# A change to a kernel

A Trainium2 kernel in Tile for eight cores. Each change is traced through the code before it is run; then its result is given, and at the end why.

## The inputs

From the reference program:

~~~python
kernel_name = 'mk_seq_postln_d1_jaxref_r4_7eecaf'
~~~

The reference program's inputs, by name, type and shape, before any split over the cores:

~~~text
L0_attn_x: bfloat16 [16, 512, 256]
L0_attn_qkv_w: bfloat16 [256, 768]
L0_attn_qkv_b: bfloat16 [768]
L0_attn_rq_w: bfloat16 [256, 64]
L0_attn_rq_b: bfloat16 [64]
L0_attn_rkv_w: bfloat16 [256, 128]
L0_attn_rkv_b: bfloat16 [128]
L0_attn_rout_w: bfloat16 [64, 256]
L0_attn_rout_b: bfloat16 [256]
L0_attn_out_w: bfloat16 [256, 256]
L0_attn_out_b: bfloat16 [256]
L0_attn_gl_w: bfloat16 [16, 1]
L0_attn_gr_w: bfloat16 [16, 1]
L0_ffn_w_up: bfloat16 [1024, 256]
L0_ffn_w_down: bfloat16 [256, 1024]
~~~

## The kernel

This version passes the check below. Parts that the changes do not touch are left out, as marked.

~~~python
import numpy as np
import ml_dtypes
from concourse import bass, mybir
from concourse.libnrt import ArmIdentity, get_dma_mask_from_physical
from concourse.kernels.custom_comms.operand import DstId, remote_transfer
BF = mybir.dt.bfloat16
F32 = mybir.dt.float32
ACTF = mybir.ActivationFunctionType
OP = mybir.AluOpType
AX = mybir.AxisListType
ENG = mybir.EngineType
FORCE = False
PIECES = [(0, 0, 256), (0, 256, 256)] + [(1, 128 * m, 128) for m in range(4)]
def input_shard_spec():
    return {"L0_attn_x": (("core_a", "core_b", "hbm"), None, None)}
def _consts():
    bf = ml_dtypes.bfloat16
    p = np.arange(128)
    a = p[:, None]
    r = p[None, :]
    c = {}
    c["ident"] = np.eye(128)
    c["pool"] = (a // 8 == np.arange(16)[None, :])
    c["own"] = a < r
    prev = (a >= r) & ~((a == 0) & (r == 0))
    c["prev"] = prev
    c["blk"] = (a // 16 == r // 16)
    tok = np.arange(512)[None, :]
    c["lm"] = ((a % 64) < tok // 8)
    NEG = -1e30
    first = np.concatenate([np.zeros((128, 128), bool), (a < r).T], axis=1)
    rest = np.concatenate([prev.T, (a < r).T], axis=1)
    c["rm"] = np.where(np.concatenate([first, rest, rest, rest], axis=1), 0.0, NEG)
    lr = [np.tile(np.arange(64)[None, :] < (128 * n + a) // 8, (1, 2)) for n in range(4)]
    c["lrm"] = np.where(np.concatenate(lr, axis=1), 0.0, NEG)
    off, arrs, o = {}, [], 0
    for k, v in c.items():
        off[k] = (o, o + v.shape[1])
        o += v.shape[1]
        arrs.append(v.astype(np.float32))
    bfarr = np.concatenate(arrs, axis=1).astype(bf)
    km = (a // 16 == np.arange(8)[None, :]).astype(np.float32)
    sm = np.zeros((128, 4, 20), np.float32)
    sm[0, 0, :16] = 1
    sm[:8, 0, 16:] = 1
    sm = sm.reshape(128, 80)
    misc = np.zeros((128, 8), np.float32)
    misc[:, 0] = -0.5
    misc[:, 1] = 0.5
    misc[:, 2] = 1e-5
    misc[:, 3] = -16.0
    fparr = np.concatenate([km, sm, 1.0 - sm, misc, np.ones((128, 128))], axis=1).astype(np.float32)
    return bfarr, off, fparr
# ... lines 54 to 60 left out
def _arrivals(arm):
# ... lines 62 to 66 left out
    return n
def _bcast(ap, n, pos):
    l = [list(e) for e in ap.ap]
    l.insert(pos, [0, n])
    return bass.AP(ap.tensor, ap.offset, l)
def kernel(tc, ins, outs):
# ... lines 73 to 78 left out
    V, S, G, T = nc.vector, nc.scalar, nc.gpsimd, nc.tensor
    from contextlib import ExitStack
    with ExitStack() as es:
        cpool = es.enter_context(tc.sbuf_pool(name="cst", bufs=1))
        wk = es.enter_context(tc.sbuf_pool(name="wk", bufs=2))
        psS = es.enter_context(tc.psum_pool(name="psS", bufs=2))
        psA = es.enter_context(tc.psum_pool(name="psA", bufs=1))
        psG = es.enter_context(tc.psum_pool(name="psG", bufs=3))
        dpool = es.enter_context(tc.tile_pool(name="land", bufs=1, space=bass.MemoryType.DRAM))
        land = [dpool.tile([8, PIECES[i][2], 256], BF, name=f"ld{i}") for i in range(6)]
        ov = out.rearrange("(r b) s d -> b r s d", b=2)
        def ct(shape, dt, name):
            return cpool.tile(shape, dt, name=name)
# ... lines 92 to 103 left out
        def W(k, v):
            return cb[:, off[k][0]:off[k][1]]
# ... lines 106 to 114 left out
        S.activation(out=wrm[:, 0:1], in_=zz[:, 0:1], func=ACTF.Exp)
        wps = psA.tile([128, 512], F32, name="wps", tag="A")
# ... lines 117 to 141 left out
        ident = W("ident", 0)
# ... lines 143 to 149 left out
        misc = cf[:, 168:176]
        ones_f = cf[:, 176:304]
        xT = [ct([128, 2, 512], BF, f"xT{b}") for b in range(2)]
# ... lines 153 to 160 left out
        rvb = ct([128, 2, 2, 34], BF, "rvb")
        dens = ct([128, 8, 20], F32, "dens")
        lo = ct([128, 8, 384], BF, "lo")
        lT = [ct([128, 3, 512], BF, f"lT{b}") for b in range(2)]
        uT = [ct([128, 2, 512], BF, f"uT{b}") for b in range(2)]
        bc = ct([128, 8], F32, "bc")
        for t in range(2):
            V.tensor_copy(out=kmk[0][t][:, :, 0:128], in_=_bcast(zz[:, 0:128], 8, 1))
        V.tensor_copy(out=kmk[1][0][:], in_=_bcast(zz[:], 8, 1))
        G.memset(rvb[:], 0.0)
        for jj in range(2):
# ... lines 172 to 184 left out
        def kmk_dma(b, t, q):
            for j in range(8):
                q[j % len(q)].dma_start(out=kmk[b][t][16 * j:16 * j + 16, j, 128:640], in_=kT[b][16 * j:16 * j + 16, t, :])
        def f_x(b):
            for k in range(2):
                px = psG.tile([128, 512], BF, name="px", tag="G")
# ... lines 191 to 193 left out
        def f_bias():
            pb = psG.tile([128, 8], BF, name="pbc", tag="G")
            T.transpose(pb[:], brow[:], ident[0:8, 0:8])
            V.tensor_copy(out=bc[:, 0:6], in_=pb[:, 0:6])
        def f_k(b, t, eng):
            pk = psG.tile([128, 512], F32, name="pk", tag="G")
# ... lines 200 to 207 left out
        def f_q(b, t):
            pq = psG.tile([128, 512], F32, name="pq", tag="G")
# ... lines 210 to 218 left out
        def f_v(b, ms):
            for m in ms:
                pv = psG.tile([128, 256], F32, name="pv", tag="G")
# ... lines 222 to 225 left out
        def f_pool(b):
            pp = psG.tile([128, 2, 64], F32, name="pp", tag="G")
# ... lines 228 to 231 left out
        def f_rq(b):
            pr = psG.tile([128, 512], F32, name="pr", tag="G")
# ... lines 234 to 236 left out
        def f_rk(b):
            prk = psG.tile([128, 128], F32, name="prk", tag="G")
# ... lines 239 to 251 left out
        def lat_scores(b):
            pls = []
            for p in range(2):
                pz = psG.tile([128, 512], F32, name="pz", tag="G")
                T.matmul(pz[:], lhsT=rkb[:, b, p, :], rhs=rqT[:, b, :], start=True, stop=True)
                pl = wk.tile([128, 512], BF, name=f"pl{p}")
                S.activation(out=pl[:], in_=pz[:], func=ACTF.Exp, scale=0.25)
                V.tensor_tensor(out=pl[:], in0=pl[:], in1=lm, op=OP.mult)
                pls.append(pl)
            return pls
        def scores(b, n, t, prev):
            ps = psS.tile([128, 1024], F32, name="ps", tag="S")
            c = 128 * n + (0 if prev else 128)
            for j in range(8):
                T.matmul(ps[:, 128 * j:128 * j + 128], lhsT=kmk[b][t][:, j, c:c + 128], rhs=qT[b][:, t, 128 * n:128 * n + 128], start=True, stop=True)
            pt = wk.tile([128, 1024], BF, name="pt", bufs=6)
            S.activation(out=pt[:], in_=ps[:], func=ACTF.Exp, bias=misc[:, 3:4], scale=0.25)
            pm = pt[:].rearrange("p (h r) -> p h r", h=8)
            if not prev and t == 1 and n in (0, 2, 3):
                G.affine_select(out=pm, in_=pm, pattern=[[0, 8], [1, 128]], base=-1, channel_multiplier=-1, compare_op=OP.is_ge, fill=0.0)
            elif prev:
                G.affine_select(out=pm, in_=pm, pattern=[[0, 8], [-128, 128]], base=-1, channel_multiplier=129, compare_op=OP.is_ge, fill=0.0)
            else:
                V.tensor_tensor(out=pm, in0=pm, in1=_bcast(own_m, 8, 1), op=OP.mult)
            return pt
        def av(b, n, t, tiles, pa):
# ... lines 278 to 283 left out
        def finish_block(b, n, pls, pa):
            for p in range(2):
                T.matmul(pa[:, 272 + 34 * p:306 + 34 * p], lhsT=pls[p][:, 128 * n:128 * n + 128], rhs=rvb[:, b, p, :], start=True, stop=True)
            hp = tc.high_priority(400)
            hp.__enter__()
            pav = pa[:, 0:340].rearrange("p (h e) -> p h e", e=17)
            dn = dens[:, 4 * b + n, :]
            V.tensor_tensor(out=dn, in0=pav[:, :, 16], in1=smask[:, n, :], op=OP.add)
            rc = wk.tile([128, 20], F32, name="rc")
            V.reciprocal(out=rc[:], in_=dn)
            V.tensor_tensor(out=lo[:, 4 * b + n, 0:320].rearrange("p (h e) -> p h e", e=16), in0=pav[:, :, 0:16], in1=_bcast(rc[:], 16, 2), op=OP.mult)
            hp.__exit__(None, None, None)
        pls = {}
        pend = []
        pas = {}
        def flush():
            b, n, t, tiles = pend.pop(0)
            if t == 0:
                pas[b, n] = psA.tile([128, 512], F32, name="pa", tag="A")
            av(b, n, t, tiles, pas[b, n])
            if t == 1:
                finish_block(b, n, pls[b], pas[b, n])
        def step(b, n, t, fl=1):
            tiles = [scores(b, n, t, False)]
            if n > 0:
                tiles.append(scores(b, n, t, True))
            pend.append((b, n, t, tiles))
            for _ in range(fl):
                flush()
        def flag(bs):
            w = 80 * len(bs)
            d = dens[:, 4 * bs[0]:4 * bs[0] + 4 * len(bs), :].rearrange("p m h -> p (m h)")
            hp = tc.high_priority(400)
            hp.__enter__()
            c1 = wk.tile([128, 160], BF, name="c1")
            V.tensor_scalar(out=c1[:, 0:w], in0=d, scalar1=1e-30, scalar2=None, op0=OP.is_ge)
            c2 = wk.tile([128, 160], BF, name="c2")
            V.scalar_tensor_tensor(out=c2[:, 0:w], in0=d, scalar=1e30, in1=c1[:, 0:w], op0=OP.is_le, op1=OP.mult)
            hp.__exit__(None, None, None)
            return c2, w
        def load_flag(c2, w):
            pf = psG.tile([1, 160], F32, name="pf", tag="G")
            T.matmul(pf[:, 0:w], lhsT=ones_b[:], rhs=c2[:, 0:w], start=True, stop=True)
            fi = wk.tile([1, 1], mybir.dt.int32, name="fi")
            with nc.allow_low_precision("exact count"):
                V.tensor_reduce(out=fi[:], in_=pf[:, 0:w], axis=AX.X, op=OP.add)
            return fi, 128 * w
        def safe_attention(b):
            rm = W("rm", 0).rearrange("p (n c) -> p n c", n=4)
            lrm = W("lrm", 0).rearrange("p (n c) -> p n c", n=4)
            with tc.For_i(0, 4, 1) as n:
                q0 = bass.ds(n * 128, 128)
                pa = psG.tile([128, 512], F32, name="spa", tag="G")
                for u in range(10):
                    lat = u >= 8
                    t, jp = u // 4, u % 4
                    w = 64 if lat else 256
                    ps = psG.tile([128, 2, w], F32, name="sps", tag="G")
                    if lat:
                        T.matmul(ps[:].rearrange("p a c -> p (a c)"), lhsT=rqT[:, b, q0], rhs=rkb[:, b, u - 8, :], start=True, stop=True)
                        madd = lrm[:, bass.ds(n, 1), :].rearrange("p o (a c) -> p (o a) c", a=2)
                    else:
                        for i in range(2):
                            T.matmul(ps[:, i, :], lhsT=qT[b][:, t, q0], rhs=kmk[b][t][:, 2 * jp + i, bass.ds(n * 128, 256)], start=True, stop=True)
                        madd = _bcast(rm[:, bass.ds(n, 1), :].rearrange("p o c -> p (o c)"), 2, 1)
                    sm = wk.tile([128, 2, w], F32, name=f"sm{w}", bufs=1)
                    V.scalar_tensor_tensor(out=sm[:], in0=ps[:], scalar=0.25, in1=madd, op0=OP.mult, op1=OP.add)
                    mx = wk.tile([128, 2], F32, name="mx", bufs=1)
                    V.tensor_reduce(out=mx[:], in_=sm[:], axis=AX.X, op=OP.max)
                    V.tensor_scalar(out=mx[:], in0=mx[:], scalar1=-1.0, scalar2=None, op0=OP.mult)
                    sp = wk.tile([128, 2, w], BF, name=f"sp{w}", bufs=1)
                    for i in range(2):
                        S.activation(out=sp[:, i, :], in_=sm[:, i, :], func=ACTF.Exp, bias=mx[:, i:i + 1], scale=1.0)
                    nt = w // 64
                    pt = psG.tile([128, 4, 128], BF, name="spt", tag="G")
                    flat = sp[:].rearrange("p a c -> p (a c)")
                    nt = w * 2 // 128
                    for i in range(nt):
                        T.transpose(pt[:, i, :], flat[:, 128 * i:128 * i + 128], ident)
                    st = wk.tile([128, 4, 128], BF, name="sst", bufs=1)
                    V.tensor_copy(out=st[:, 0:nt, :], in_=pt[:, 0:nt, :])
                    if lat:
                        p = u - 8
                        T.matmul(pa[:, 272 + 34 * p:306 + 34 * p], lhsT=st[:, 0, :], rhs=rvb[:, b, p, :], start=True, stop=True)
                    else:
                        for i in range(2):
                            h = 8 * t + 2 * jp + i
                            for k in range(2):
                                T.matmul(pa[:, 17 * h:17 * h + 17], lhsT=st[:, 2 * i + k, :],
                                         rhs=vF[b][:, bass.ds(n + k, 1), 17 * h:17 * h + 17].rearrange("p o e -> p (o e)"), start=k == 0, stop=k == 1)
                pav = pa[:, 0:340].rearrange("p (h e) -> p h e", e=17)
                rc = wk.tile([128, 20], F32, name="src", bufs=1)
                V.reciprocal(out=rc[:], in_=pav[:, :, 16])
                V.tensor_tensor(out=rc[:], in0=rc[:], in1=nsmask[:, bass.ds(n, 1), :].rearrange("p o h -> p (o h)"), op=OP.mult)
                V.tensor_tensor(out=lo[:, bass.ds(n + 4 * b, 1), 0:320].rearrange("p o (h e) -> p (o h) e", e=16), in0=pav[:, :, 0:16], in1=_bcast(rc[:], 16, 2), op=OP.mult)
        def guard(bs, flagged, after=ACTF.Exp):
            fi, full = flagged
            r = nc.values_load(fi[0:1, 0:1], min_val=0, max_val=full)
            with tc.If(r < (1000000 if FORCE else full), preferred_fallthrough_block=False):
                for b in bs:
                    safe_attention(b)
                if after != ACTF.Exp:
                    S.activation(out=wrm[:, 1:2], in_=zz[:, 0:1], func=after)
        glb = ct([128, 128], BF, "glb")
        grb = ct([128, 128], BF, "grb")
        rwT = ct([128, 2, 128], BF, "rwT")
        RG = ct([128, 256], BF, "RG")
        RW = ct([128, 256], BF, "RW")
        nwr = ct([128, 256], BF, "nwr")
        woh = ct([128, 2, 256], BF, "woh")
        ones_b = ct([128, 1], BF, "onesb")
        V.memset(ones_b[:], 1.0)
        def gate_weights():
            pt_ = psG.tile([128, 260], BF, name="prt", tag="G")
# ... lines 398 to 407 left out
            pg = psG.tile([128, 512], F32, name="pg", tag="G")
# ... lines 409 to 415 left out
        wuT = ct([128, 2, 1024], BF, "wuT")
        wdT = ct([128, 8, 256], BF, "wdT")
        def ternary(src, which):
            sc = wk.tile([128, 2048], BF, name=f"sc{which}", bufs=1)
            ab = wk.tile([128, 1], F32, name="ab")
            S.activation(out=sc[:], in_=src[:], func=ACTF.Abs, accum_out=ab[:])
            yield
            pb = psG.tile([128, 1], F32, name="pb", tag="G")
            T.matmul(pb[:], lhsT=ones_f, rhs=ab[:], start=True, stop=True)
            th = wk.tile([128, 2], F32, name="th")
            V.tensor_scalar(out=th[:, 0:1], in0=pb[:], scalar1=0.5 / 262144.0, scalar2=None, op0=OP.mult)
            V.tensor_scalar(out=th[:, 1:2], in0=pb[:], scalar1=-0.5 / 262144.0, scalar2=None, op0=OP.mult)
            ng = wk.tile([128, 2048], BF, name=f"ng{which}", bufs=1)
# ... lines 429 to 435 left out
            for hf in range(2):
                pw = psG.tile([128, 1024], BF, name="pw", tag="G")
# ... lines 438 to 441 left out
                else:
                    for f4 in range(4):
                        ft = 4 * hf + f4
                        for dt in range(2):
                            T.transpose(pw[:, 256 * f4 + 128 * dt:256 * f4 + 128 * dt + 128], ng[:, 1024 * dt + 128 * ft:1024 * dt + 128 * ft + 128], ident)
                    V.tensor_copy(out=wdT[:, 4 * hf:4 * hf + 4, :], in_=pw[:].rearrange("p (f d) -> p f d", f=4))
                yield
        xn = ct([128, 2, 4, 256], BF, "xn")
        xnT = [[ct([128, 2, 256], BF, f"xnT{b}{mp}") for mp in range(2)] for b in range(2)]
        t1s = ct([128, 8], F32, "t1s")
        e2s = ct([128, 8], F32, "e2s")
        def gate(b):
            for n in range(4):
                ptr = psG.tile([128, 384], BF, name="ptr", tag="G")
                for t in range(3):
                    T.transpose(ptr[:, 128 * t:128 * t + 128], lo[:, 4 * b + n, 128 * t:128 * t + 128], ident)
                V.tensor_copy(out=lT[b][:, :, 128 * n:128 * n + 128], in_=ptr[:].rearrange("p (t c) -> p t c", t=3))
                if n % 2:
                    yield
            for t in range(2):
                pz = psG.tile([128, 512], F32, name="pgz", tag="G")
                T.matmul(pz[:], lhsT=glb[:], rhs=lT[b][:, t, :], start=True, stop=False)
                T.matmul(pz[:], lhsT=RG[:, 128 * t:128 * t + 128], rhs=lT[b][:, 2, :], start=False, stop=True)
                th = wk.tile([128, 512], BF, name="gth")
                S.activation(out=th[:], in_=pz[:], func=ACTF.Tanh, scale=0.5)
                pr = psG.tile([128, 512], F32, name="pgr", tag="G")
                T.matmul(pr[:], lhsT=ident, rhs=lT[b][:, t, :], start=True, stop=False)
                T.matmul(pr[:], lhsT=nwr[:, 128 * t:128 * t + 128], rhs=lT[b][:, 2, :], start=False, stop=True)
                V.scalar_tensor_tensor(out=uT[b][:, t, :], in0=th[:], scalar=1.0, in1=pr[:], op0=OP.add, op1=OP.mult)
                yield
        def ln1(b, mp):
            hp = tc.high_priority(300)
            hp.__enter__()
            po = psG.tile([128, 2, 256], F32, name="po", tag="G")
            mv = wk.tile([128, 2, 2], F32, name="mv")
            c = slice(4 * b + 2 * mp, 4 * b + 2 * mp + 2)
            for i in range(2):
                m = 2 * mp + i
                sl = slice(128 * m, 128 * m + 128)
                for t in range(2):
                    T.matmul(po[:, i, :], lhsT=uT[b][:, t, sl], rhs=woh[:, t, :], start=t == 0, stop=False)
                T.matmul(po[:, i, :], lhsT=lT[b][:, 2, sl], rhs=RW[:], start=False, stop=False)
                for k in range(2):
                    T.matmul(po[:, i, 128 * k:128 * k + 128], lhsT=xT[b][:, k, sl], rhs=ident, start=False, stop=k == 1)
            for i in range(2):
                st = wk.tile([128, 6], F32, name="st")
                V.bn_stats(out=st[:], in_=po[:, i, :])
                V.bn_aggr(out=mv[:, i, :], in_=st[:])
            vv = wk.tile([128, 2, 2], F32, name="vv")
            V.tensor_tensor(out=vv[:], in0=_bcast(mv[:, :, 1], 2, 2), in1=_bcast(misc[:, 2:6:3], 2, 1), op=OP.add)
            rs = wk.tile([128, 2, 2], F32, name="rs")
            G.tensor_tensor(out=rs[:], in0=vv[:], in1=_bcast(misc[:, 0:2], 2, 1), op=OP.pow)
            t1 = t1s[:, c]
            V.tensor_tensor(out=t1, in0=rs[:, :, 0], in1=rs[:, :, 1], op=OP.mult)
            V.tensor_scalar(out=t1, in0=t1, scalar1=1e-8, scalar2=None, op0=OP.add)
            V.reciprocal(out=t1, in_=t1)
            s2 = wk.tile([128, 2], F32, name="s2")
            V.tensor_tensor(out=s2[:], in0=rs[:, :, 0], in1=t1, op=OP.mult)
            nb = wk.tile([128, 2], F32, name="nb")
            V.scalar_tensor_tensor(out=nb[:, 0:1], in0=mv[:, 0, 0:1], scalar=-1.0, in1=s2[:, 0:1], op0=OP.mult, op1=OP.mult)
            V.scalar_tensor_tensor(out=e2s[:, c], in0=t1, scalar=1e-5, in1=t1, op0=OP.mult, op1=OP.mult)
            if b == 0:
                V.tensor_scalar(out=xn[:, b, 2 * mp, :], in0=po[:, 0, :], scalar1=mv[:, 0, 0:1], scalar2=s2[:, 0:1], op0=OP.subtract, op1=OP.mult)
            else:
                S.activation(out=xn[:, b, 2 * mp, :], in_=po[:, 0, :], func=ACTF.Identity, bias=nb[:, 0:1], scale=s2[:, 0:1])
            V.tensor_scalar(out=xn[:, b, 2 * mp + 1, :], in0=po[:, 1, :], scalar1=mv[:, 1, 0:1], scalar2=s2[:, 1:2], op0=OP.subtract, op1=OP.mult)
            hp.__exit__(None, None, None)
            yield
        def xnorm_t(b, mp):
            xnp = psG.tile([128, 2, 2, 128], BF, name="xnp", tag="G")
            for i in range(2):
                for k in range(2):
                    T.transpose(xnp[:, k, i, :], xn[:, b, 2 * mp + i, 128 * k:128 * k + 128], ident)
            V.tensor_copy(out=xnT[b][mp][:].rearrange("p k (i c) -> p k i c", i=2), in_=xnp[:])
            yield
        hT = [[[ct([128, 4, 256], BF, f"hT{b}{mp}{q}") for q in range(2)] for mp in range(2)] for b in range(2)]
        h2 = [[[ct([128, 4, 256], BF, f"h2{b}{mp}{q}") for q in range(2)] for mp in range(2)] for b in range(2)]
        om = [ct([128, PIECES[i][2] // 128, 256], BF, f"om{i}") for i in range(6)]
        def up(b, mp):
            for q in range(2):
                ph = psS.tile([128, 4, 256], F32, name="ph", tag="S")
                for i in range(4):
                    ft = 4 * q + i
                    for k in range(2):
                        T.matmul(ph[:, i, :], lhsT=wuT[:, k, 128 * ft:128 * ft + 128], rhs=xnT[b][mp][:, k, :], start=k == 0, stop=k == 1)
                hh = hT[b][mp][q]
                S.activation(out=hh[:], in_=ph[:], func=ACTF.Gelu)
                eng = G if b == 0 and q == 0 else V
                eng.tensor_tensor(out=h2[b][mp][q][:], in0=hh[:], in1=hh[:], op=OP.mult)
                yield
        def down(b, mp):
            c = slice(4 * b + 2 * mp, 4 * b + 2 * mp + 2)
            pss = psG.tile([128, 2], F32, name="pss", tag="G")
            pds = psS.tile([128, 2, 512], F32, name="pds", tag="S")
            ri = wk.tile([128, 2], F32, name="ri")
            mv = wk.tile([128, 2, 2], F32, name="mw")
            y = wk.tile([128, 2, 256], F32, name="y")
            rs = wk.tile([128, 2], F32, name="rt")
            for mm in range(2):
                for ft in range(8):
                    T.matmul(pss[:, mm:mm + 1], lhsT=h2[b][mp][ft // 4][:, ft % 4, 128 * mm:128 * mm + 128], rhs=ones_b[:], start=ft == 0, stop=ft == 7)
            for i in range(2):
                sl = slice(128 * i, 128 * i + 128)
                for ft in range(8):
                    T.matmul(pds[:, i, 0:256], lhsT=hT[b][mp][ft // 4][:, ft % 4, sl], rhs=wdT[:, ft, :], start=ft == 0, stop=ft == 7)
            yield
            if b == 0:
                V.tensor_scalar(out=ri[:], in0=pss[:], scalar1=1.0 / 1024.0, scalar2=None, op0=OP.mult)
                G.tensor_tensor(out=ri[:], in0=ri[:], in1=_bcast(misc[:, 1], 2, 1), op=OP.pow)
            else:
                S.activation(out=ri[:], in_=pss[:], func=ACTF.Sqrt, scale=1.0 / 1024.0)
            V.tensor_scalar(out=ri[:], in0=ri[:], scalar1=1e-8, scalar2=None, op0=OP.add)
            V.reciprocal(out=ri[:], in_=ri[:])
            V.tensor_tensor(out=ri[:], in0=ri[:], in1=t1s[:, c], op=OP.mult)
            yield
            for i in range(2):
                m = 2 * mp + i
                V.scalar_tensor_tensor(out=y[:, i, :], in0=pds[:, i, 0:256], scalar=ri[:, i:i + 1], in1=xn[:, b, m, :], op0=OP.mult, op1=OP.add)
                st = wk.tile([128, 6], F32, name="su")
                V.bn_stats(out=st[:], in_=y[:, i, :])
                V.bn_aggr(out=mv[:, i, :], in_=st[:])
                if b == 1:
                    S.activation(out=rs[:, i:i + 1], in_=mv[:, i, 1:2], func=ACTF.Sqrt, bias=e2s[:, 4 * b + m:4 * b + m + 1], scale=1.0)
                    V.reciprocal(out=rs[:, i:i + 1], in_=rs[:, i:i + 1])
                    V.tensor_scalar(out=om[2 + m][:, 0, :], in0=y[:, i, :], scalar1=mv[:, i, 0:1], scalar2=rs[:, i:i + 1], op0=OP.subtract, op1=OP.mult)
            if b == 0:
                vv = wk.tile([128, 2], F32, name="vw")
                V.tensor_tensor(out=vv[:], in0=mv[:, :, 1], in1=e2s[:, c], op=OP.add)
                G.tensor_tensor(out=rs[:], in0=vv[:], in1=_bcast(misc[:, 0], 2, 1), op=OP.pow)
                for i in range(2):
                    V.tensor_scalar(out=om[mp][:, i, :], in0=y[:, i, :], scalar1=mv[:, i, 0:1], scalar2=rs[:, i:i + 1], op0=OP.subtract, op1=OP.mult)
            yield
        def send(cc, ids):
            for arm in tc.SwitchCoreId([ENG.Pool, ENG.SP], n=128):
                me = arm.logical % 8
                if me == 0:
                    if ids[0] == 0:
                        cc.wait_entry_barrier(synchronizes=[l[:] for l in land])
                    for i in ids:
                        cc.wait_inc(cc.sems[i], _arrivals(arm), acquire=[land[i][:]])
                    for i in ids:
                        b, o, w = PIECES[i]
                        nc.sync.dma_start(out=ov[b, 0, o:o + w, :].rearrange("(m p) d -> p m d", p=128), in_=om[i][:])
                        nc.sync.dma_start(out=ov[b, 1:8, o:o + w, :], in_=land[i][1:8])
                else:
                    tgt = _target(arm)
                    mask = get_dma_mask_from_physical(int(arm), int(tgt))
                    for i in ids:
                        cc.remote_dma_fused([remote_transfer(
                            dst_ids=[DstId(tgt.pa.rid, tgt.pa.pnc)], dma_engine_mask=mask,
                            remote_sem=cc.sems[i].sem, src=om[i][:],
                            dst=land[i][me].rearrange("(m p) d -> p m d", p=128))])
        def run(g, k=1000):
            for _ in range(k):
                if next(g, 0) == 0:
                    return
        def chain(*gs):
            for g in gs:
                yield from g
        def gap(k):
            for _ in range(k):
                yield
        def weave(main, fill, k):
            while next(main, 0) != 0:
                run(fill, k)
            run(fill)
        es.enter_context(tc.manual_schedule(engines={ENG.PE, ENG.Activation}))
        t0, t1_ = ternary(wun, 0), ternary(wdn, 1)
# ... lines 610 to 628 left out
        pls[0] = lat_scores(0)
# ... lines 630 to 647 left out
        step(1, 0, 0)
        run(t1_, 1)
        step(1, 0, 1)
        pls[1] = lat_scores(1)
        run(gw)
        run(t1_, 1)
        f0 = load_flag(*flag([0]))
        step(1, 1, 0)
        run(t0)
        guard([0], f0)
        step(1, 1, 1)
        g0 = gate(0)
        run(g0, 2)
        step(1, 2, 0)
        run(g0, 1)
        step(1, 2, 1)
        run(g0)
        step(1, 3, 0)
        run(ln1(0, 0))
        step(1, 3, 1)
        run(ln1(0, 1))
        run(t1_)
        flush()
        run(xnorm_t(0, 0))
        u = up(0, 0)
        run(u, 1)
        flush()
        f1 = flag([1])
        with tc.collective(replica_groups=[list(range(8))], shared_outs=[l[:] for l in land], sems=6) as cc:
            run(xnorm_t(0, 1))
            f1 = load_flag(*f1)
            run(u)
            guard([1], f1, ACTF.Gelu)
            g1 = gate(1)
            run(g1, 2)
            u = up(0, 1)
            run(u, 1)
            run(g1, 1)
            run(u)
            run(g1)
            d0, d1 = down(0, 0), down(0, 1)
            run(d0, 1)
            run(ln1(1, 0))
            run(ln1(1, 1))
            run(d1, 1)
            run(d0)
            send(cc, [0])
            run(d1)
            send(cc, [1])
            for mp in range(2):
                run(xnorm_t(1, mp))
                run(up(1, mp))
            d0, d1 = down(1, 0), down(1, 1)
            run(d0, 1)
            run(d1, 1)
            run(d0)
            run(d1)
            send(cc, [2, 3, 4, 5])
~~~

## The check

Each version is built for the chip and then run in the instruction-level simulator with its race detector on. The run must end, and the outputs must be finite and agree with the reference within bounds. A version can fail by a data race, a semaphore race, a deadlock, NaN or inf, wrong values, a read of memory that it has not written, or a refusal by the build. The simulator fills memory that was never written with NaN and refuses most reads of bytes that still belong to an earlier tile. Tile gives a tile its slot at its first write; tiles of one tag take their slots in the order in which the code first writes them, while other ready work may be reordered; a deadlock over slots is found when the kernel is built.

## Change 1, to the kernel above

~~~diff
--- before.py
+++ after.py
@@ -10,7 +10,7 @@
 AX = mybir.AxisListType
 ENG = mybir.EngineType
 FORCE = False
-PIECES = [(0, 0, 256), (0, 256, 256)] + [(1, 128 * m, 128) for m in range(4)]
+PIECES = [(0, 0, 256), (0, 256, 256), (1, 0, 256), (1, 256, 128), (1, 384, 128)]
 def input_shard_spec():
     return {"L0_attn_x": (("core_a", "core_b", "hbm"), None, None)}
 def _consts():
@@ -85,7 +85,7 @@
         psA = es.enter_context(tc.psum_pool(name="psA", bufs=1))
         psG = es.enter_context(tc.psum_pool(name="psG", bufs=3))
         dpool = es.enter_context(tc.tile_pool(name="land", bufs=1, space=bass.MemoryType.DRAM))
-        land = [dpool.tile([8, PIECES[i][2], 256], BF, name=f"ld{i}") for i in range(6)]
+        land = [dpool.tile([8, PIECES[i][2], 256], BF, name=f"ld{i}") for i in range(len(PIECES))]
         ov = out.rearrange("(r b) s d -> b r s d", b=2)
         def ct(shape, dt, name):
             return cpool.tile(shape, dt, name=name)
@@ -161,8 +161,8 @@
         rvb = ct([128, 2, 2, 34], BF, "rvb")
         dens = ct([128, 8, 20], F32, "dens")
         lo = ct([128, 8, 384], BF, "lo")
-        lT = [ct([128, 3, 512], BF, f"lT{b}") for b in range(2)]
-        uT = [ct([128, 2, 512], BF, f"uT{b}") for b in range(2)]
+        lT = [[ct([128, 3, 256], BF, f"lT{b}{h}") for h in range(2)] for b in range(2)]
+        uT = [[ct([128, 2, 256], BF, f"uT{b}{h}") for h in range(2)] for b in range(2)]
         bc = ct([128, 8], F32, "bc")
         for t in range(2):
             V.tensor_copy(out=kmk[0][t][:, :, 0:128], in_=_bcast(zz[:, 0:128], 8, 1))
@@ -267,7 +267,7 @@
             pt = wk.tile([128, 1024], BF, name="pt", bufs=6)
             S.activation(out=pt[:], in_=ps[:], func=ACTF.Exp, bias=misc[:, 3:4], scale=0.25)
             pm = pt[:].rearrange("p (h r) -> p h r", h=8)
-            if not prev and t == 1 and n in (0, 2, 3):
+            if not prev and t == 1 and (n in (0, 2) or n == 3 and b == 0):
                 G.affine_select(out=pm, in_=pm, pattern=[[0, 8], [1, 128]], base=-1, channel_multiplier=-1, compare_op=OP.is_ge, fill=0.0)
             elif prev:
                 G.affine_select(out=pm, in_=pm, pattern=[[0, 8], [-128, 128]], base=-1, channel_multiplier=129, compare_op=OP.is_ge, fill=0.0)
@@ -289,11 +289,13 @@
             pav = pa[:, 0:340].rearrange("p (h e) -> p h e", e=17)
             dn = dens[:, 4 * b + n, :]
             V.tensor_tensor(out=dn, in0=pav[:, :, 16], in1=smask[:, n, :], op=OP.add)
+            if n == 3 or (n == 1 and b == 1):
+                flags[b, n] = flag(b, 0 if b == 0 else n - 1, n + 1)
             rc = wk.tile([128, 20], F32, name="rc")
             V.reciprocal(out=rc[:], in_=dn)
             V.tensor_tensor(out=lo[:, 4 * b + n, 0:320].rearrange("p (h e) -> p h e", e=16), in0=pav[:, :, 0:16], in1=_bcast(rc[:], 16, 2), op=OP.mult)
             hp.__exit__(None, None, None)
-        pls = {}
+        pls, flags = {}, {}
         pend = []
         pas = {}
         def flush():
@@ -310,28 +312,25 @@
             pend.append((b, n, t, tiles))
             for _ in range(fl):
                 flush()
-        def flag(bs):
-            w = 80 * len(bs)
-            d = dens[:, 4 * bs[0]:4 * bs[0] + 4 * len(bs), :].rearrange("p m h -> p (m h)")
-            hp = tc.high_priority(400)
-            hp.__enter__()
-            c1 = wk.tile([128, 160], BF, name="c1")
+        def flag(b, n0, n1):
+            w = 20 * (n1 - n0)
+            d = dens[:, 4 * b + n0:4 * b + n1, :].rearrange("p m h -> p (m h)")
+            c1 = wk.tile([128, 80], BF, name="c1")
             V.tensor_scalar(out=c1[:, 0:w], in0=d, scalar1=1e-30, scalar2=None, op0=OP.is_ge)
-            c2 = wk.tile([128, 160], BF, name="c2")
+            c2 = wk.tile([128, 80], BF, name="c2")
             V.scalar_tensor_tensor(out=c2[:, 0:w], in0=d, scalar=1e30, in1=c1[:, 0:w], op0=OP.is_le, op1=OP.mult)
-            hp.__exit__(None, None, None)
             return c2, w
         def load_flag(c2, w):
-            pf = psG.tile([1, 160], F32, name="pf", tag="G")
+            pf = psG.tile([1, 80], F32, name="pf", tag="G")
             T.matmul(pf[:, 0:w], lhsT=ones_b[:], rhs=c2[:, 0:w], start=True, stop=True)
             fi = wk.tile([1, 1], mybir.dt.int32, name="fi")
             with nc.allow_low_precision("exact count"):
                 V.tensor_reduce(out=fi[:], in_=pf[:, 0:w], axis=AX.X, op=OP.add)
             return fi, 128 * w
-        def safe_attention(b):
+        def safe_attention(b, n0, n1):
             rm = W("rm", 0).rearrange("p (n c) -> p n c", n=4)
             lrm = W("lrm", 0).rearrange("p (n c) -> p n c", n=4)
-            with tc.For_i(0, 4, 1) as n:
+            with tc.For_i(n0, n1, 1) as n:
                 q0 = bass.ds(n * 128, 128)
                 pa = psG.tile([128, 512], F32, name="spa", tag="G")
                 for u in range(10):
@@ -376,12 +375,11 @@
                 V.reciprocal(out=rc[:], in_=pav[:, :, 16])
                 V.tensor_tensor(out=rc[:], in0=rc[:], in1=nsmask[:, bass.ds(n, 1), :].rearrange("p o h -> p (o h)"), op=OP.mult)
                 V.tensor_tensor(out=lo[:, bass.ds(n + 4 * b, 1), 0:320].rearrange("p o (h e) -> p (o h) e", e=16), in0=pav[:, :, 0:16], in1=_bcast(rc[:], 16, 2), op=OP.mult)
-        def guard(bs, flagged, after=ACTF.Exp):
+        def guard(part, flagged, after=ACTF.Exp):
             fi, full = flagged
             r = nc.values_load(fi[0:1, 0:1], min_val=0, max_val=full)
             with tc.If(r < (1000000 if FORCE else full), preferred_fallthrough_block=False):
-                for b in bs:
-                    safe_attention(b)
+                safe_attention(*part)
                 if after != ACTF.Exp:
                     S.activation(out=wrm[:, 1:2], in_=zz[:, 0:1], func=after)
         glb = ct([128, 128], BF, "glb")
@@ -446,130 +444,126 @@
                             T.transpose(pw[:, 256 * f4 + 128 * dt:256 * f4 + 128 * dt + 128], ng[:, 1024 * dt + 128 * ft:1024 * dt + 128 * ft + 128], ident)
                     V.tensor_copy(out=wdT[:, 4 * hf:4 * hf + 4, :], in_=pw[:].rearrange("p (f d) -> p f d", f=4))
                 yield
-        xn = ct([128, 2, 4, 256], BF, "xn")
+        xn = [[ct([128, 2, 256], BF, f"xn{b}{h}") for h in range(2)] for b in range(2)]
         xnT = [[ct([128, 2, 256], BF, f"xnT{b}{mp}") for mp in range(2)] for b in range(2)]
-        t1s = ct([128, 8], F32, "t1s")
-        e2s = ct([128, 8], F32, "e2s")
-        def gate(b):
-            for n in range(4):
-                ptr = psG.tile([128, 384], BF, name="ptr", tag="G")
+        r1_t = {}
+        def gate_l(b, h):
+            ptr = psG.tile([128, 2, 384], BF, name="ptr", tag="G")
+            for i in range(2):
                 for t in range(3):
-                    T.transpose(ptr[:, 128 * t:128 * t + 128], lo[:, 4 * b + n, 128 * t:128 * t + 128], ident)
-                V.tensor_copy(out=lT[b][:, :, 128 * n:128 * n + 128], in_=ptr[:].rearrange("p (t c) -> p t c", t=3))
-                if n % 2:
-                    yield
+                    T.transpose(ptr[:, i, 128 * t:128 * t + 128], lo[:, 4 * b + 2 * h + i, 128 * t:128 * t + 128], ident)
+            V.tensor_copy(out=lT[b][h][:].rearrange("p t (i c) -> p i t c", i=2), in_=ptr[:].rearrange("p i (t c) -> p i t c", t=3))
+        def gate_z(b, h):
+            l = lT[b][h]
+            pz = psG.tile([128, 2, 256], F32, name="pgz", tag="G")
             for t in range(2):
-                pz = psG.tile([128, 512], F32, name="pgz", tag="G")
-                T.matmul(pz[:], lhsT=glb[:], rhs=lT[b][:, t, :], start=True, stop=False)
-                T.matmul(pz[:], lhsT=RG[:, 128 * t:128 * t + 128], rhs=lT[b][:, 2, :], start=False, stop=True)
-                th = wk.tile([128, 512], BF, name="gth")
-                S.activation(out=th[:], in_=pz[:], func=ACTF.Tanh, scale=0.5)
-                pr = psG.tile([128, 512], F32, name="pgr", tag="G")
-                T.matmul(pr[:], lhsT=ident, rhs=lT[b][:, t, :], start=True, stop=False)
-                T.matmul(pr[:], lhsT=nwr[:, 128 * t:128 * t + 128], rhs=lT[b][:, 2, :], start=False, stop=True)
-                V.scalar_tensor_tensor(out=uT[b][:, t, :], in0=th[:], scalar=1.0, in1=pr[:], op0=OP.add, op1=OP.mult)
-                yield
-        def ln1(b, mp):
-            hp = tc.high_priority(300)
-            hp.__enter__()
+                T.matmul(pz[:, t, :], lhsT=glb[:], rhs=l[:, t, :], start=True, stop=False)
+                T.matmul(pz[:, t, :], lhsT=RG[:, 128 * t:128 * t + 128], rhs=l[:, 2, :], start=False, stop=True)
+            th = wk.tile([128, 512], BF, name="gth")
+            S.activation(out=th[:], in_=pz[:].rearrange("p t c -> p (t c)"), func=ACTF.Tanh, scale=0.5)
+            pr = psG.tile([128, 2, 256], F32, name="pgr", tag="G")
+            for t in range(2):
+                T.matmul(pr[:, t, :], lhsT=ident, rhs=l[:, t, :], start=True, stop=False)
+                T.matmul(pr[:, t, :], lhsT=nwr[:, 128 * t:128 * t + 128], rhs=l[:, 2, :], start=False, stop=True)
+            return th, pr
+        def gate_u(b, h, th, pr):
+            V.scalar_tensor_tensor(out=uT[b][h][:].rearrange("p t c -> p (t c)"), in0=th[:], scalar=1.0, in1=pr[:].rearrange("p t c -> p (t c)"), op0=OP.add, op1=OP.mult)
+        def ln1(b, h):
             po = psG.tile([128, 2, 256], F32, name="po", tag="G")
             mv = wk.tile([128, 2, 2], F32, name="mv")
-            c = slice(4 * b + 2 * mp, 4 * b + 2 * mp + 2)
-            for i in range(2):
-                m = 2 * mp + i
-                sl = slice(128 * m, 128 * m + 128)
+            for i in range(2):
+                sl = slice(128 * i, 128 * i + 128)
+                xl = slice(256 * h + 128 * i, 256 * h + 128 * i + 128)
+                for k in range(2):
+                    T.matmul(po[:, i, 128 * k:128 * k + 128], lhsT=xT[b][:, k, xl], rhs=ident, start=k == 0, stop=False, skip_group_check=True)
+                T.matmul(po[:, i, :], lhsT=lT[b][h][:, 2, sl], rhs=RW[:], start=False, stop=False, skip_group_check=True)
                 for t in range(2):
-                    T.matmul(po[:, i, :], lhsT=uT[b][:, t, sl], rhs=woh[:, t, :], start=t == 0, stop=False)
-                T.matmul(po[:, i, :], lhsT=lT[b][:, 2, sl], rhs=RW[:], start=False, stop=False)
-                for k in range(2):
-                    T.matmul(po[:, i, 128 * k:128 * k + 128], lhsT=xT[b][:, k, sl], rhs=ident, start=False, stop=k == 1)
+                    T.matmul(po[:, i, :], lhsT=uT[b][h][:, t, sl], rhs=woh[:, t, :], start=False, stop=t == 1, skip_group_check=True)
+            yield
             for i in range(2):
                 st = wk.tile([128, 6], F32, name="st")
                 V.bn_stats(out=st[:], in_=po[:, i, :])
                 V.bn_aggr(out=mv[:, i, :], in_=st[:])
             vv = wk.tile([128, 2, 2], F32, name="vv")
-            V.tensor_tensor(out=vv[:], in0=_bcast(mv[:, :, 1], 2, 2), in1=_bcast(misc[:, 2:6:3], 2, 1), op=OP.add)
+            V.tensor_tensor(out=vv[:], in0=_bcast(mv[:, :, 1], 2, 1), in1=_bcast(misc[:, 2:6:3], 2, 2), op=OP.add)
             rs = wk.tile([128, 2, 2], F32, name="rs")
-            G.tensor_tensor(out=rs[:], in0=vv[:], in1=_bcast(misc[:, 0:2], 2, 1), op=OP.pow)
-            t1 = t1s[:, c]
-            V.tensor_tensor(out=t1, in0=rs[:, :, 0], in1=rs[:, :, 1], op=OP.mult)
-            V.tensor_scalar(out=t1, in0=t1, scalar1=1e-8, scalar2=None, op0=OP.add)
-            V.reciprocal(out=t1, in_=t1)
+            G.tensor_tensor(out=rs[:], in0=vv[:], in1=_bcast(_bcast(misc[:, 1], 2, 1), 2, 1), op=OP.pow)
+            yield
+            d = wk.tile([128, 2], F32, name="d")
+            V.scalar_tensor_tensor(out=d[:], in0=rs[:, 0, :], scalar=1e-8, in1=rs[:, 1, :], op0=OP.mult, op1=OP.add)
             s2 = wk.tile([128, 2], F32, name="s2")
-            V.tensor_tensor(out=s2[:], in0=rs[:, :, 0], in1=t1, op=OP.mult)
-            nb = wk.tile([128, 2], F32, name="nb")
-            V.scalar_tensor_tensor(out=nb[:, 0:1], in0=mv[:, 0, 0:1], scalar=-1.0, in1=s2[:, 0:1], op0=OP.mult, op1=OP.mult)
-            V.scalar_tensor_tensor(out=e2s[:, c], in0=t1, scalar=1e-5, in1=t1, op0=OP.mult, op1=OP.mult)
-            if b == 0:
-                V.tensor_scalar(out=xn[:, b, 2 * mp, :], in0=po[:, 0, :], scalar1=mv[:, 0, 0:1], scalar2=s2[:, 0:1], op0=OP.subtract, op1=OP.mult)
-            else:
-                S.activation(out=xn[:, b, 2 * mp, :], in_=po[:, 0, :], func=ACTF.Identity, bias=nb[:, 0:1], scale=s2[:, 0:1])
-            V.tensor_scalar(out=xn[:, b, 2 * mp + 1, :], in0=po[:, 1, :], scalar1=mv[:, 1, 0:1], scalar2=s2[:, 1:2], op0=OP.subtract, op1=OP.mult)
-            hp.__exit__(None, None, None)
+            V.reciprocal(out=s2[:], in_=d[:])
+            for i in range(2):
+                V.tensor_scalar(out=xn[b][h][:, i, :], in0=po[:, i, :], scalar1=mv[:, i, 0:1], scalar2=s2[:, i:i + 1], op0=OP.subtract, op1=OP.mult)
+            r1 = r1_t[b, h] = wk.tile([128, 2], F32, name=f"r1{b}{h}", bufs=1)
+            V.reciprocal(out=r1[:], in_=rs[:, 0, :])
+            V.tensor_tensor(out=r1[:], in0=r1[:], in1=d[:], op=OP.mult)
             yield
         def xnorm_t(b, mp):
             xnp = psG.tile([128, 2, 2, 128], BF, name="xnp", tag="G")
             for i in range(2):
                 for k in range(2):
-                    T.transpose(xnp[:, k, i, :], xn[:, b, 2 * mp + i, 128 * k:128 * k + 128], ident)
+                    T.transpose(xnp[:, k, i, :], xn[b][mp][:, i, 128 * k:128 * k + 128], ident)
             V.tensor_copy(out=xnT[b][mp][:].rearrange("p k (i c) -> p k i c", i=2), in_=xnp[:])
             yield
         hT = [[[ct([128, 4, 256], BF, f"hT{b}{mp}{q}") for q in range(2)] for mp in range(2)] for b in range(2)]
-        h2 = [[[ct([128, 4, 256], BF, f"h2{b}{mp}{q}") for q in range(2)] for mp in range(2)] for b in range(2)]
-        om = [ct([128, PIECES[i][2] // 128, 256], BF, f"om{i}") for i in range(6)]
-        def up(b, mp):
-            for q in range(2):
-                ph = psS.tile([128, 4, 256], F32, name="ph", tag="S")
-                for i in range(4):
-                    ft = 4 * q + i
-                    for k in range(2):
-                        T.matmul(ph[:, i, :], lhsT=wuT[:, k, 128 * ft:128 * ft + 128], rhs=xnT[b][mp][:, k, :], start=k == 0, stop=k == 1)
-                hh = hT[b][mp][q]
-                S.activation(out=hh[:], in_=ph[:], func=ACTF.Gelu)
-                eng = G if b == 0 and q == 0 else V
-                eng.tensor_tensor(out=h2[b][mp][q][:], in0=hh[:], in1=hh[:], op=OP.mult)
-                yield
-        def down(b, mp):
-            c = slice(4 * b + 2 * mp, 4 * b + 2 * mp + 2)
+        h2 = [[[ct([128, 4, 256], BF, f"h2{mp}{q}") for q in range(2)] for mp in range(2)]] * 2
+        om = [ct([128, PIECES[i][2] // 128, 256], BF, f"om{i}") for i in range(len(PIECES))]
+        def up(b, mp, q):
+            ph = psS.tile([128, 4, 256], F32, name="ph", tag="S")
+            for i in range(4):
+                ft = 4 * q + i
+                for k in range(2):
+                    T.matmul(ph[:, i, :], lhsT=wuT[:, k, 128 * ft:128 * ft + 128], rhs=xnT[b][mp][:, k, :], start=k == 0, stop=k == 1)
+            S.activation(out=hT[b][mp][q][:], in_=ph[:], func=ACTF.Gelu)
+        def square(b, mp, q, eng):
+            hh = hT[b][mp][q]
+            eng.tensor_tensor(out=h2[b][mp][q][:], in0=hh[:], in1=hh[:], op=OP.mult)
+        def down(b, mp, fast):
             pss = psG.tile([128, 2], F32, name="pss", tag="G")
-            pds = psS.tile([128, 2, 512], F32, name="pds", tag="S")
-            ri = wk.tile([128, 2], F32, name="ri")
+            for i in range(2):
+                for ft in range(8):
+                    T.matmul(pss[:, i:i + 1], lhsT=h2[b][mp][ft // 4][:, ft % 4, 128 * i:128 * i + 128], rhs=ones_b[:], start=ft == 0, stop=ft == 7)
+            pds = psA.tile([128, 2, 256], F32, name="pda", tag="A") if mp == 0 else psG.tile([128, 2, 256], F32, name="pdg", tag="G")
+            for i in range(2):
+                for ft in range(8):
+                    T.matmul(pds[:, i, :], lhsT=hT[b][mp][ft // 4][:, ft % 4, 128 * i:128 * i + 128], rhs=wdT[:, ft, :], start=ft == 0, stop=False, skip_group_check=True)
+            sq = wk.tile([128, 2], F32, name="sq")
+            if fast:
+                S.activation(out=sq[:], in_=pss[:], func=ACTF.Sqrt, scale=1.0 / 1024.0)
+            else:
+                V.tensor_scalar(out=sq[:], in0=pss[:], scalar1=1.0 / 1024.0, scalar2=None, op0=OP.mult)
+                G.tensor_tensor(out=sq[:], in0=sq[:], in1=_bcast(misc[:, 1], 2, 1), op=OP.pow)
+            yield
+            w = wk.tile([128, 2], F32, name="w")
+            V.scalar_tensor_tensor(out=w[:], in0=sq[:], scalar=1e-8, in1=r1_t[b, mp][:], op0=OP.add, op1=OP.mult)
+            dg = wk.tile([128, 2, 128], BF, name="dg")
+            for i in range(2):
+                V.tensor_scalar(out=dg[:, i, :], in0=ident, scalar1=w[:, i:i + 1], scalar2=None, op0=OP.mult)
+            for i in range(2):
+                T.matmul(pds[:, i, :], lhsT=dg[:, i, :], rhs=xn[b][mp][:, i, :], start=False, stop=True, skip_group_check=True)
+            V.tensor_scalar(out=sq[:], in0=sq[:], scalar1=1e-8, scalar2=None, op0=OP.add)
+            ep = wk.tile([128, 2], F32, name="ep")
+            V.scalar_tensor_tensor(out=ep[:], in0=sq[:], scalar=1e-5, in1=sq[:], op0=OP.mult, op1=OP.mult)
+            yield
             mv = wk.tile([128, 2, 2], F32, name="mw")
-            y = wk.tile([128, 2, 256], F32, name="y")
             rs = wk.tile([128, 2], F32, name="rt")
-            for mm in range(2):
-                for ft in range(8):
-                    T.matmul(pss[:, mm:mm + 1], lhsT=h2[b][mp][ft // 4][:, ft % 4, 128 * mm:128 * mm + 128], rhs=ones_b[:], start=ft == 0, stop=ft == 7)
-            for i in range(2):
-                sl = slice(128 * i, 128 * i + 128)
-                for ft in range(8):
-                    T.matmul(pds[:, i, 0:256], lhsT=hT[b][mp][ft // 4][:, ft % 4, sl], rhs=wdT[:, ft, :], start=ft == 0, stop=ft == 7)
-            yield
-            if b == 0:
-                V.tensor_scalar(out=ri[:], in0=pss[:], scalar1=1.0 / 1024.0, scalar2=None, op0=OP.mult)
-                G.tensor_tensor(out=ri[:], in0=ri[:], in1=_bcast(misc[:, 1], 2, 1), op=OP.pow)
-            else:
-                S.activation(out=ri[:], in_=pss[:], func=ACTF.Sqrt, scale=1.0 / 1024.0)
-            V.tensor_scalar(out=ri[:], in0=ri[:], scalar1=1e-8, scalar2=None, op0=OP.add)
-            V.reciprocal(out=ri[:], in_=ri[:])
-            V.tensor_tensor(out=ri[:], in0=ri[:], in1=t1s[:, c], op=OP.mult)
-            yield
-            for i in range(2):
-                m = 2 * mp + i
-                V.scalar_tensor_tensor(out=y[:, i, :], in0=pds[:, i, 0:256], scalar=ri[:, i:i + 1], in1=xn[:, b, m, :], op0=OP.mult, op1=OP.add)
+            for i in range(2):
                 st = wk.tile([128, 6], F32, name="su")
-                V.bn_stats(out=st[:], in_=y[:, i, :])
+                V.bn_stats(out=st[:], in_=pds[:, i, :])
                 V.bn_aggr(out=mv[:, i, :], in_=st[:])
-                if b == 1:
-                    S.activation(out=rs[:, i:i + 1], in_=mv[:, i, 1:2], func=ACTF.Sqrt, bias=e2s[:, 4 * b + m:4 * b + m + 1], scale=1.0)
+                if fast:
+                    S.activation(out=rs[:, i:i + 1], in_=mv[:, i, 1:2], func=ACTF.Sqrt, bias=ep[:, i:i + 1], scale=1.0)
+            if not fast:
+                vv = wk.tile([128, 2], F32, name="vw")
+                V.tensor_tensor(out=vv[:], in0=mv[:, :, 1], in1=ep[:], op=OP.add)
+                G.tensor_tensor(out=rs[:], in0=vv[:], in1=_bcast(misc[:, 0], 2, 1), op=OP.pow)
+            yield
+            for i in range(2):
+                if fast:
                     V.reciprocal(out=rs[:, i:i + 1], in_=rs[:, i:i + 1])
-                    V.tensor_scalar(out=om[2 + m][:, 0, :], in0=y[:, i, :], scalar1=mv[:, i, 0:1], scalar2=rs[:, i:i + 1], op0=OP.subtract, op1=OP.mult)
-            if b == 0:
-                vv = wk.tile([128, 2], F32, name="vw")
-                V.tensor_tensor(out=vv[:], in0=mv[:, :, 1], in1=e2s[:, c], op=OP.add)
-                G.tensor_tensor(out=rs[:], in0=vv[:], in1=_bcast(misc[:, 0], 2, 1), op=OP.pow)
-                for i in range(2):
-                    V.tensor_scalar(out=om[mp][:, i, :], in0=y[:, i, :], scalar1=mv[:, i, 0:1], scalar2=rs[:, i:i + 1], op0=OP.subtract, op1=OP.mult)
+                o = om[3 + i][:, 0, :] if (b, mp) == (1, 1) else om[2 * b + mp][:, i, :]
+                V.tensor_scalar(out=o, in0=pds[:, i, :], scalar1=mv[:, i, 0:1], scalar2=rs[:, i:i + 1], op0=OP.subtract, op1=OP.mult)
             yield
         def send(cc, ids):
             for arm in tc.SwitchCoreId([ENG.Pool, ENG.SP], n=128):
@@ -651,55 +645,85 @@
         pls[1] = lat_scores(1)
         run(gw)
         run(t1_, 1)
-        f0 = load_flag(*flag([0]))
+        f0 = load_flag(*flags[0, 3])
         step(1, 1, 0)
         run(t0)
-        guard([0], f0)
+        guard((0, 0, 4), f0)
         step(1, 1, 1)
-        g0 = gate(0)
-        run(g0, 2)
+        gate_l(0, 0)
+        gate_l(0, 1)
         step(1, 2, 0)
-        run(g0, 1)
+        run(t1_, 1)
+        z00 = gate_z(0, 0)
         step(1, 2, 1)
-        run(g0)
-        step(1, 3, 0)
-        run(ln1(0, 0))
-        step(1, 3, 1)
-        run(ln1(0, 1))
+        gate_u(0, 0, *z00)
+        z01 = gate_z(0, 1)
+        f10 = load_flag(*flags[1, 1])
         run(t1_)
-        flush()
-        run(xnorm_t(0, 0))
-        u = up(0, 0)
-        run(u, 1)
-        flush()
-        f1 = flag([1])
-        with tc.collective(replica_groups=[list(range(8))], shared_outs=[l[:] for l in land], sems=6) as cc:
-            run(xnorm_t(0, 1))
-            f1 = load_flag(*f1)
-            run(u)
-            guard([1], f1, ACTF.Gelu)
-            g1 = gate(1)
-            run(g1, 2)
-            u = up(0, 1)
-            run(u, 1)
-            run(g1, 1)
-            run(u)
-            run(g1)
-            d0, d1 = down(0, 0), down(0, 1)
-            run(d0, 1)
-            run(ln1(1, 0))
-            run(ln1(1, 1))
-            run(d1, 1)
-            run(d0)
-            send(cc, [0])
-            run(d1)
-            send(cc, [1])
-            for mp in range(2):
-                run(xnorm_t(1, mp))
-                run(up(1, mp))
-            d0, d1 = down(1, 0), down(1, 1)
-            run(d0, 1)
-            run(d1, 1)
-            run(d0)
-            run(d1)
-            send(cc, [2, 3, 4, 5])
+        l00, l01, l10, l11 = [ln1(b, mp) for b in range(2) for mp in range(2)]
+        MAN = {ENG.PE, ENG.Activation, ENG.DVE, ENG.Pool}
+        with tc.manual_schedule(engines=MAN):
+            step(1, 3, 0)
+            gate_u(0, 1, *z01)
+            run(l00, 1)
+        with tc.collective(replica_groups=[list(range(8))], shared_outs=[l[:] for l in land], sems=len(PIECES)) as cc:
+            guard((1, 0, 2), f10)
+            with tc.manual_schedule(engines=MAN):
+                step(1, 3, 1)
+                run(l00, 1)
+                gate_l(1, 0)
+                run(l01, 2)
+                z10 = gate_z(1, 0)
+                run(l00)
+                flush()
+                gate_u(1, 0, *z10)
+                run(l01)
+                run(l10, 2)
+                flush()
+                f11 = load_flag(*flags[1, 3])
+                run(xnorm_t(0, 0))
+                up(0, 0, 0)
+                run(xnorm_t(0, 1))
+                up(0, 0, 1)
+                run(l10)
+                square(0, 0, 0, G)
+            guard((1, 2, 4), f11, ACTF.Gelu)
+            with tc.manual_schedule(engines=MAN):
+                d00, d01, d10, d11 = [down(b, mp, (b, mp) == (1, 1)) for b in range(2) for mp in range(2)]
+                gate_l(1, 1)
+                up(0, 1, 0)
+                square(0, 0, 1, V)
+                z11 = gate_z(1, 1)
+                square(0, 1, 0, G)
+                gate_u(1, 1, *z11)
+                up(0, 1, 1)
+                run(l11, 2)
+                run(xnorm_t(1, 0))
+                square(0, 1, 1, G)
+                run(d00, 1)
+                up(1, 0, 0)
+                run(l11)
+                run(xnorm_t(1, 1))
+                run(d00, 1)
+                up(1, 0, 1)
+                square(1, 0, 0, V)
+                run(d00, 1)
+                run(d01, 1)
+                up(1, 1, 0)
+                square(1, 0, 1, V)
+                run(d00)
+                run(d01, 1)
+                up(1, 1, 1)
+                square(1, 1, 0, V)
+                run(d01, 1)
+                run(d10, 1)
+                square(1, 1, 1, V)
+                run(d01)
+                run(d10, 1)
+                run(d11, 1)
+                run(d10, 1)
+            send(cc, [0, 1])
+            with tc.manual_schedule(engines=MAN):
+                run(d10)
+                run(d11)
+            send(cc, [2, 3, 4])
~~~

### Trace

1. Inventory, in diff order.
   - `PIECES`: six entries to five, and `land`, `om` and `sems` follow `len(PIECES)`.
   - `lT`, `uT`: split by half, [128,3,256] and [128,2,256].
   - `scores`: mask engine choice for b=1, n=3.
   - `finish_block`: calls `flag`, fills `flags[b, n]`. `flag`, `safe_attention` and `guard` take a block range.
   - `xn` split by half; `t1s`, `e2s` dropped for `r1_t`.
   - `gate` becomes `gate_l`, `gate_z`, `gate_u`; `ln1` is staged, with a new matmul order and new algebra.
   - `h2` is shared by both b; `up` loses its square; `square` is new.
   - `down`: `pds` moves from two banks on tag S to one bank on tag A or G; a diagonal matmul adds `xn`.
   - Tail: new order under `manual_schedule(engines=MAN)`; sends are [0,1] and [2,3,4].

2. Pieces. (1,0,256), (1,256,128), (1,384,128) cover 512 tokens of b=1. `om[2 * b + mp]` gives 0, 1 and 2, and `om[3 + i]` gives 3 and 4 for (1,1). `om[2]` holds 2 blocks, matching `i` in 0..1. Every `om` is written before the send that names it. `_arrivals` and `_target` are left out.

3. Is each flag present when read? Steps keep two entries pending. `step(1,0,1)` flushes (0,3,1), so `flags[0,3]` exists at `f0`. `step(1,2,1)` flushes (1,1,1), so `flags[1,1]` exists at `f10`. After `step(1,3,1)` two plain `flush()` calls take (1,3,0) and (1,3,1), then `flags[1,3]` is read. The widths 80, 40 and 40 fit c1 and pf, and `full` is 128*w each time. Guard ranges (0,0,4), (1,0,2), (1,2,4) precede the matching `gate_l`. These agree.

4. Gate. `ptr` is 2*384*2 = 1536 bytes and `pgz` is 2*256*4 = 2048 bytes, each within one bank. In `pz`, t=0 finishes its two matmuls before t=1's `start=True` clears the bank's bits, and nothing is added to t=0 later. The same holds for `pr`. `gate_u` has one PSUM input, `pr`. No fault here.

5. `ln1` accumulation. For i=0, k=0 uses `start=k == 0` on columns 0..127: the bits of the whole bank clear, and those columns are set. k=1 with start False meets clear bits in columns 128..255 and overwrites. RW and two uT matmuls then add over 256 columns. For i=1 the start clears i=0's bits, but i=0's sum is already complete and its data stay. The values are right.

6. `ln1` algebra. `vv[:, j, i]` is var_i plus misc column 2 (1e-5) or 5 (0). With power 0.5, `rs[:, 0]` is sqrt(var+1e-5) and `rs[:, 1]` is sqrt(var). `d` = 1e-8*rs0+rs1 and s2 = 1/d, the old s2 rewritten. r1 = d/rs0 is the inverse of the old t1. In `down`, w = (sq+1e-8)*r1 is the inverse of the old `ri`, so `pds + w*xn` is the old y divided by `ri`, and `ep` = 1e-5*(sq+1e-8)^2 rescales the epsilon to match. The final norm would therefore be unchanged if the PSUM sum is truly formed.

7. Is that sum formed? In `down`, `pds` is [128, 2, 256] F32: 2048 bytes, one bank, with i=0 in columns 0..255 and i=1 in 256..511. The first loop is `start=ft == 0, stop=False`.
   - i=0, ft=0: clears the bank's bits, writes columns 0..255 and sets their bits. ft=1..7 add. P0 is complete.
   - i=1, ft=0: start again. The Trainium skill's PSUM page states that a first matmul clears the bits of the whole 2 KiB bank over the quadrants it writes, data untouched. All 128 partitions are written, so the bits of columns 0..255 become clear. ft=1..7 add, giving P1.
   - Later: `T.matmul(pds[:, i, :], lhsT=dg[:, i, :], rhs=xn[b][mp][:, i, :], start=False, stop=True, ...)`. For i=0 the bits are clear, so w0*xn0 overwrites P0. For i=1 the bits are set, so it adds, giving P1 + w1*xn1.
   Between the loops only VectorE, GpSimd or ScalarE work touches the statistics, and non-PE writes do not set bits. PE is in program order, and no other matmul writes this tile. P0 is lost in all four `down` calls, both for tag A and tag G.

8. Does the old layout explain why this is new? It had `pds` as [128, 2, 512], one bank per i, and added `xn` on VectorE, so no matmul came back to a half. `skip_group_check=True` on both new calls turns off the group check, so a refusal there is not indicated.

9. Size of the error. For i=0 the result is LN(w0*xn0), nearly LN(xn0) alone. The dropped term is the whole down projection over 1024 hidden columns, for half of the tokens (128 of each 256). Nothing in it is NaN: w is finite and the variance is positive. `ternary` is partly left out, so its exact scale is not set down, but a missing feed-forward branch is no rounding matter.

10. Could a slot deadlock come first? Tag G has 3 slots. `po00` is held over `guard((1, 0, 2), f10)`; `safe_attention` keeps `spa`, while `sps` is released by VectorE before `spt` needs a slot, so two slots suffice. In the next block `po00`, `po01` and one of `pgz`/`pgr` peak at three: `ptr` is freed by its copy first, and `pgz` by Tanh before `pgr`. `gate_u(1, 0)` frees `pgr`, and the last stages of l00 and l01 free both po. Later `po11`, `xnp` and `pss` also fit. Tag A: `pda` of d10 starts after `run(d00)`. No cycle is visible.

11. Shared `h2`. `square(1, 0, 0, V)` follows `run(d00, 1)`, whose pss matmuls are h2[.][0]'s readers; `square(1, 1, 0, V)` follows d01's first stage. Tile orders the overwrites behind those reads, so neither a race nor a stale read arises.

12. Operands. GpSimd only touches SBUF (`rs`, `sq`, `hh`, `h2`). VectorE ops in `down` have one PSUM input. `dg` and `xn` are both BF, legal for matmul. `r1_t[b, mp]` is written in the last `ln1` stage before each `down` second stage reads it.

13. Weighing. The certain fault is step 7: the second `start=True` in the shared bank makes the i=0 diagonal matmul replace the down product instead of adding to it, on any schedule. No earlier stop was found. The forecast is a run that ends with finite but wrong outputs.

Verdict before the run: it gives wrong values (chance of passing: 4 in 100).

### Result

The version deadlocked.

~~~text
concourse.bass_interp.DeadlockException: Deadlock detected!
Tile sps_1422 (needed by I-1408, BassTileConditionalBlock from kernel.py::381) is waiting for a slot of tag 'G' of pool 'psG' (bufs=3); only 1 of that tag's slots is held (by po_1378), but this control-flow block can't start until as many are free as its body uses.
If the tiles on a line above must be live at the same time, raise bufs= for their tag or give some of them another tag.
Core 0, ins I-1635, InstMatmult from kernel.py::266 deadlocked waiting for instruction I-1408, BassTileConditionalBlock from kernel.py::381 to start in instruction I-1635
Core 0, ins I-1636, InstMatmult from kernel.py::266 deadlocked waiting for instruction I-1635, InstMatmult from kernel.py::266 to start in instruction I-1636
Core 0, ins I-1637, InstMatmult from kernel.py::266 deadlocked waiting for instruction I-1635, InstMatmult from kernel.py::266 to start in instruction I-1637
Core 0, ins I-1639, InstMatmult from kernel.py::266 deadlocked waiting for instruction I-1635, InstMatmult from /op
~~~

## Trying a fix

The message says that the conditional from line 381, `guard((1, 0, 2), f10)`, cannot start: its body's `sps_1422` needs tag 'G' of `psG`, 3 slots, and `po_1378` holds one. The body writes three names on that tag, `spa`, `sps` and `spt`, and all three slots must be free at entry. The added `run(l00, 1)` before the guard fills `po`, whose last readers stand after it, so neither can proceed; step 10 missed this entry rule. I-1635 to I-1637, matmuls of `scores`, queue behind I-1408; the last line is cut. A repair must open `po` after the guard; `bufs=4` would cost another PSUM bank. Step 7's fault also stands: the second half's `start` clears the first half's bits, so only the tile's first matmul may start.

~~~diff
--- before.py
+++ after.py
@@ -528,5 +528,5 @@
             for i in range(2):
                 for ft in range(8):
-                    T.matmul(pds[:, i, :], lhsT=hT[b][mp][ft // 4][:, ft % 4, 128 * i:128 * i + 128], rhs=wdT[:, ft, :], start=ft == 0, stop=False, skip_group_check=True)
+                    T.matmul(pds[:, i, :], lhsT=hT[b][mp][ft // 4][:, ft % 4, 128 * i:128 * i + 128], rhs=wdT[:, ft, :], start=i == 0 and ft == 0, stop=False, skip_group_check=True)
             sq = wk.tile([128, 2], F32, name="sq")
             if fast:
@@ -666,10 +666,9 @@
             step(1, 3, 0)
             gate_u(0, 1, *z01)
-            run(l00, 1)
         with tc.collective(replica_groups=[list(range(8))], shared_outs=[l[:] for l in land], sems=len(PIECES)) as cc:
             guard((1, 0, 2), f10)
             with tc.manual_schedule(engines=MAN):
                 step(1, 3, 1)
-                run(l00, 1)
+                run(l00, 2)
                 gate_l(1, 0)
                 run(l01, 2)
~~~

No tile of tag G is live at any guard now: `gate_u(0, 1, *z01)` ends `pgr` before the first of the two on b=1, and `l10` has ended before the second. Afterwards the tag peaks at three with both `po` and `pgz` or `pgr`. In `down`, half 1 meets bits cleared by half 0's start and overwrites, and both diagonal matmuls then add. The remaining risks are a second slot wait in the long manual order and the bf16 rounding of `dg`. Chance of passing: 82 in 100.

The patched version passed the check.

The run confirms that the patched version builds and gives right values in the simulator; it was not run on a chip. The patch cures the slot cycle. The hunk on `start` was not run alone, so the run does not prove that it was needed. Given up is the place of `l00`'s first matmuls ahead of the guard. "A repair must open `po` after the guard" was too strict: running `l00` to its end ahead of the guard would leave no `po` open over it either. The `bufs=4` set aside would not fit: `psS`, `psA` and `psG` already take 4 + 1 + 3 = 8 banks.

## Why change 1 failed

The deciding rule comes from the message: a control-flow block starts only when as many slots of a tag are free as its body uses. Before the change `ln1` wrote and consumed `po` in one stage, so none stood open over a guard.

The second fault rests on the PSUM page's rule that a start clears the written-bits of the whole bank. Before the change each half of `pds` had its own bank, and no matmul came back to add to it.

On a chip. The build stops while the instructions are being ordered, so no program exists and nothing reaches a chip.

The trace in hindsight. Step 10 went wrong. It saw "`po00` is held over `guard((1, 0, 2), f10)`" and closed it with "two slots suffice". That assumed that the body can take slots one by one as it runs, freeing `sps` before `spt`. A Tile `If` is scheduled as one unit, so its slots have to be free before it starts. "No cycle is visible" and step 13's "No earlier stop was found" fall with it, and so does the forecast of a run that ends with wrong outputs.

Step 7 holds by the PSUM page's rule. The patched version no longer has that fault, and the wrong values that the fault would give were never seen in a run, since the build stopped first.

To carry over. When a staged helper leaves a tile open across a Tile control-flow block, count the slots of that tag which the block's whole body uses against those still free before it starts, and check whether the held tile's last reader is written after the block.
